# A change to a kernel

A Trainium2 kernel in raw Bass. Each change is traced through the code before it is run; then its result is given, and at the end why.

## The inputs

From the reference program:

~~~python
kernel_name = 'mk_adaln_d2_jaxref_r8_4f40ed'
~~~

The reference program's inputs, by name, type and shape:

~~~text
L0_attn_x: float32 [16, 512, 128]
L0_attn_w_attn: float32 [128, 384]
L0_attn_w_proj: float32 [128, 128]
L0_ffn_W_r: float32 [128, 128]
L0_ffn_W_k: float32 [128, 128]
L0_ffn_W_v: float32 [128, 128]
L0_ffn_mu_r: float32 [128]
L0_ffn_mu_k: float32 [128]
L0_c: float32 [16, 128]
L0_wmod: float32 [128, 768]
L1_attn_Wq: float32 [128, 128]
L1_attn_Wk: float32 [128, 128]
L1_attn_Wv: float32 [128, 128]
L1_attn_Wg: float32 [128, 128]
L1_attn_Wo: float32 [128, 128]
L1_attn_gn_w: float32 [128]
L1_attn_gn_b: float32 [128]
L1_ffn_Wqkv: float32 [384, 128]
L1_ffn_bqkv: float32 [384]
L1_ffn_Wo: float32 [128, 128]
L1_ffn_bo: float32 [128]
L1_ffn_g1: float32 [128]
L1_ffn_be1: float32 [128]
L1_ffn_g2: float32 [128]
L1_ffn_be2: float32 [128]
L1_ffn_Wg: float32 [8, 128]
L1_ffn_W1: float32 [8, 128, 512]
L1_ffn_b1: float32 [8, 512]
L1_ffn_W2: float32 [8, 512, 128]
L1_ffn_b2: float32 [8, 128]
L1_c: float32 [16, 128]
L1_wmod: float32 [128, 768]
~~~

## The kernel

This version passes the check below. Parts that the changes do not touch are left out, as marked.

~~~python
from contextlib import ExitStack
import concourse.bass as bass
from concourse import mybir
F32 = mybir.dt.float32
I32 = mybir.dt.int32
U32 = mybir.dt.uint32
ALU = mybir.AluOpType
ACT = mybir.ActivationFunctionType
AX = mybir.AxisListType
B, T, C = 16, 512, 128
P = 128
TPB = T // P
NT = B * TPB
# ... lines 14 to 18 left out
E, DF = 8, 512
FC = DF // P
SLOTS = 71
CAP = B * T + P
TO, RS, MR, XO, GO = P, P + 1, P + 2, P + 3, 2 * P + 3
ROW = 3 * P + 3
NEG = -2.0 ** 100
PE_ = P + E
ds = bass.ds
# ... lines 28 to 36 left out
        sb = lambda n, s, d=F32: ctx.enter_context(nc.sbuf_tensor(n, s, d))
        sem = lambda n: ctx.enter_context(nc.semaphore(n))
# ... lines 39 to 164 left out
                def link(ins):
                    count[0] += 1
                    ins.then_inc(chain, 1)
                    v.wait_ge(chain, count[0])
# ... lines 169 to 203 left out
def finish_stats_vector(v, K, var_ready, std_ready, rstd_ready, part=0, n=slice(0, NT)):
# ... lines 205 to 219 left out
def finish_stats_scalar(act, K, var_ready, std_ready, rstd_ready, part=0, n=slice(0, NT)):
# ... lines 221 to 226 left out
def attention(nc, A, K, layer):
# ... lines 228 to 231 left out
    K.cleared = sorted(nc.released_uncleared_semaphores)
    with ExitStack() as ctx:
        sb = lambda n, s, d=F32: ctx.enter_context(nc.sbuf_tensor(f"a{layer}_{n}", s, d))
        sem = lambda n: ctx.enter_context(nc.semaphore(f"a{layer}_{n}"))
        pb = lambda n: ctx.enter_context(nc.psum_tensor(f"a{layer}_{n}", [P, 512], F32))
        pS = [pb(f"pS{c}") for c in range(3)]
        pR, pT, pQ, pI, pO = pb("pR"), pb("pT"), pb("pQ"), pb("pI"), pb("pO")
# ... lines 239 to 244 left out
        R = sb("R", [P, H, J])
# ... lines 246 to 265 left out
        half_done, tab_in = sem("half_done"), sem("tab_in")
        xn_ready, xn_T, hT_ready = sem("xn_ready"), sem("xn_T"), sem("hT_ready")
        qkv_ps, v_ready, e_ready, qk_ready = sem("qkv_ps"), sem("v_ready"), sem("e_ready"), sem("qk_ready")
        ones_set, relu_done = sem("ones_set"), sem("relu_done")
# ... lines 270 to 281 left out
        def tile(t, n):
            return t[:, ds(n, 1), :].rearrange("p a f -> p (a f)")
# ... lines 284 to 510 left out
        def pe_batch(pe, b, last=False, first=False):
# ... lines 512 to 531 left out
        def act_batch(act, b, half, last=False, more=True):
# ... lines 533 to 554 left out
        def vec_batch(v, b, last=False):
            for t in range(TPB):
                before, out, done = near(b, t, -1), near(b, t, -3), near(b, t, -4)
# ... lines 558 to 579 left out
        def pool_batch(pool, b, half, last=False):
# ... lines 581 to 589 left out
        with nc.Block() as block:
# ... lines 591 to 686 left out
            def _(sp):
                if layer == 0:
# ... lines 689 to 696 left out
                    sp.dma_start(K.w1[:, :, DF + FC:], A["L1_ffn_b2"].rearrange("(a e) f -> a e f", a=1)
                                 .to_broadcast([P, E, P])).then_inc(tab_in, 16)
                    sp.wait_ge(tab_in, 10 * 16)
                if layer == 1:
                    by_batch = A["xs"].rearrange("(t p b) f -> b p t f", p=P, t=TPB)
                    by_group = A["xs"].rearrange("(g n p) f -> g p n f", p=P, n=4)
                    with sp.Fori(0, B - 1) as b:
                        sp.wait_ge(x_done, 4 * b + 4)
                        sp.dma_start(by_batch[ds(b, 1), :, :, :].rearrange("o p t f -> (o p) t f"),
                                     K.X[:, ds(4 * b, 4), :]).then_inc(x_out, 16)
                    for t in range(TPB):
                        sp.wait_ge(x_done, 4 * (B - 1) + t + 1)
                        sp.dma_start(by_batch[B - 1, :, t, :], K.X[:, 4 * (B - 1) + t, :]).then_inc(x_out, 16)
                        if t == 0:
                            sp.wait_ge(x_out, 16 * B)
                            for g in range(4):
                                sp.dma_start(K.X[:, 4 * g:4 * g + 4, :], by_group[g]).then_inc(x_back, 16)
# ... lines 714 to 716 left out
def token_shift_ffn(nc, A, K):
    with ExitStack() as ctx:
        sb = lambda n, s, d=F32: ctx.enter_context(nc.sbuf_tensor(f"f_{n}", s, d))
        sem = lambda n: ctx.enter_context(nc.semaphore(f"f_{n}"))
        pb = lambda n: [ctx.enter_context(nc.psum_tensor(f"f_{n}{i}", [P, 512], F32)) for i in range(2)]
        pT, pK, pR, pV = pb("pT"), pb("pK"), pb("pR"), pb("pV")
# ... lines 723 to 740 left out
        def act_normalise(act, b):
            for t in range(TPB):
                wait(act, xn_T, 4 * b - 3 + t)
                act.activation(xn[:, t, :], K.X[:, ds(4 * b + t, 1), :].rearrange("p a f -> p (a f)"), ACT.Identity,
                               bias=K.nmr[:, ds(4 * b + t, 1)], scale=K.rstd[:, ds(4 * b + t, 1)]).then_inc(xn_ready, 1)
        def act_h(act, b, p):
            act.wait_ge(xn_T, 4 * b + 4)
            wait(act, xr_ready, b - 1)
            act.activation(h[:, p, 1:T + 1], pT[p][:, :], ACT.Identity, bias=K.mod[:, SB0, ds(b, 1)],
                           scale=K.mod[:, CB0, ds(b, 1)]).then_inc(h_ready, 1)
        def pe_h(pe, b, p):
            for t in range(TPB):
# ... lines 753 to 755 left out
                pe.transpose(pT[p][:, t * P:(t + 1) * P], xn[:, t, :], K.ident[:, :]).then_inc(xn_T, 1)
        def pool_diff(pool, b, p):
            pool.wait_ge(h_ready, b + 1)
            wait(pool, xr_ready, b - 1)
            pool.tensor_tensor(d[:, p, :], h[:, p, 1:T + 1], h[:, p, 0:T], ALU.subtract).then_inc(d_ready, 1)
        def vec_mix(v, b, p):
            v.wait_ge(d_ready, b + 1)
            wait(v, k_ps, b - 1)
            v.scalar_tensor_tensor(out=xk[:, p, :], in0=d[:, p, :], scalar=K.cols[:, MU_K:MU_K + 1],
                                   in1=h[:, p, 0:T], op0=ALU.mult, op1=ALU.add).then_inc(xk_ready, 1)
            wait(v, r_ps, b - 1)
            v.scalar_tensor_tensor(out=xr[:, p, :], in0=d[:, p, :], scalar=K.cols[:, MU_R:MU_R + 1],
                                   in1=h[:, p, 0:T], op0=ALU.mult, op1=ALU.add).then_inc(xr_ready, 1)
# ... lines 769 to 797 left out
        def vec_gate(v, b, p):
# ... lines 799 to 801 left out
            v.tensor_tensor(vm[:, p, :], pV[p][:, :], sg[:, p, :], ALU.mult).then_inc(vm_ready, 1)
# ... lines 803 to 809 left out
        def pe_rows(pe):
            pe.wait_ge(prep_set, 2)
            for e in range(E):
                at = 32 * (e % 4)
# ... lines 814 to 834 left out
        def vec_columns(v):
# ... lines 836 to 841 left out
            for i, to in enumerate((BQ, BK)):
                v.tensor_tensor(K.cols[:, to:to + 1], K.cols[:, to:to + 1], bias_ps[i][:, 0:1], ALU.subtract).then_inc(prep_done, 1)
            v.tensor_scalar(K.cols[:, BVO:BVO + 1], bias_ps[2][:, 0:1], -1.0, None, ALU.mult).then_inc(prep_done, 1)
# ... lines 845 to 857 left out
        def there(b):
            return not isinstance(b, int) or 0 <= b < B
# ... lines 860 to 877 left out
        def vec_step(v, s, p):
            if there(s + 1):
                vec_mix(v, s + 1, 1 - p)
            if there(s - 1):
                vec_gate(v, s - 1, 1 - p)
            if there(s - 2):
                vec_stats(v, s - 2)
            if there(s - 1):
                vec_residual(v, s - 1, 1 - p)
# ... lines 887 to 889 left out
        def run(e, step, between=None):
            step(e, 0, 0)
            if between:
                between(e)
            step(e, 1, 1)
            with e.Fori(1, B // 2 - 2) as i:
                step(e, 2 * i, 0)
                step(e, 2 * i + 1, 1)
            for s in range(B - 4, B + 1):
                step(e, s, s % 2)
        with nc.Block() as block:
# ... lines 901 to 927 left out
            def _(pool):
                pool.tensor_copy(be1[:, :], K.cols[:, BE1:BE1 + 1].to_broadcast([P, P])).then_inc(prep_set, 1)
                pool.tensor_scalar(wg1[:, :], K.wg8[:, :], K.cols[:, G1:G1 + 1], None, ALU.mult).then_inc(prep_set, 1)
                b2 = K.w1[:, :, DF + FC:]
                pool.wait_ge(rstd_ready, 2)
                pool.tensor_tensor(b2, b2, K.rows[:, 1, :].unsqueeze(1).to_broadcast([P, E, P]), ALU.add).then_inc(b2_done, 1)
# ... lines 934 to 942 left out
def attend_and_route(nc, A, K, slot_row, expert, out):
    G = NT // 4
    left = sorted(set(nc.released_uncleared_semaphores) - set(K.cleared))
    UG, RG, VG = 7, 6, 5
    with ExitStack() as ctx:
        sb = lambda n, s, d=F32: ctx.enter_context(nc.sbuf_tensor(f"m_{n}", s, d))
        sem = lambda n: ctx.enter_context(nc.semaphore(f"m_{n}"))
        pb = lambda n: ctx.enter_context(nc.psum_tensor(f"m_{n}", [P, 512], F32))
        pT, pq, pk, pS, pO = (pb(n) for n in ("pT", "pq", "pk", "pS", "pO"))
# ... lines 952 to 961 left out
        U, S = sb("U", [P, 4 * UG, P]), sb("S", [P, 4 * RG, ROW])
# ... lines 963 to 970 left out
        x_in = [sem(f"x_in{g}") for g in range(G)]
# ... lines 972 to 980 left out
        before, ones, steps = (sb(n, [P, P]) for n in ("before", "ones", "steps"))
        tie, caps, ids = sb("tie", [P, E]), sb("caps", [P, E]), sb("ids", [P, NT])
        c8, ubn = K.c8, sb("ubn", [P, 4, 6])
        uln, umv, pick, raw = sb("uln", [P, 8]), sb("umv", [P, 16, 2]), sb("pick", [P, 8, E]), sb("raw", [P, 16, E])
        gb = sb("gb", [P, P])
        best, posf = sb("best", [P, 8]), sb("posf", [P, 8])
# ... lines 987 to 995 stand in the diff
        ln_ready, uln_ready = sem("ln"), sem("uln")
        chain, hot_ready, pos_ps, pos_read, dest_ready = (sem("chain"), sem("hot_ready"), sem("pos_ps"), sem("pos_read"),
# ... lines 998 to 1004 stand in the diff
        over = lambda row: row.unsqueeze(1).to_broadcast([P, 4, P])
        by_e = lambda t, n: t.unsqueeze(2).to_broadcast([P, n, E])
        ring = lambda g: slice(4 * (g % RG), 4 * (g % RG) + 4)
        pair = lambda r: span(r, RG)
# ... lines 1009 to 1018 left out
        def vec_x_var(v, part, n):
            mean0, m20, mean1, m21 = (K.bn[:, n, i] for i in (1, 2, 4, 5))
            v.tensor_tensor(K.diff[:, n], mean0, mean1, ALU.subtract).then_inc(var_ready, 1)
            v.tensor_tensor(K.var[:, n], m20, m21, ALU.add).then_inc(var_ready, 1)
            v.wait_ge(var_ready, 5 * part + 2)
            v.scalar_tensor_tensor(out=K.std[:, n], in0=K.diff[:, n], scalar=P / 4.0, in1=K.diff[:, n],
                                   op0=ALU.mult, op1=ALU.mult).then_inc(var_ready, 1)
# ... lines 1026 to 1028 left out
        def vec_x_offset(v, part, n):
            v.wait_ge(std_ready, part + 1)
            v.wait_ge(var_ready, 5 * part + 5)
            v.scalar_tensor_tensor(out=K.nmr[:, n], in0=K.diff[:, n], scalar=-0.5, in1=K.rstd[:, n],
                                   op0=ALU.mult, op1=ALU.mult).then_inc(rstd_ready, 1)
        def act_xn(act, g):
            wait(act, h1_ready, g)
            wait(act, rstd_ready, sum(1 for _, lo, hi in PARTS.values() if g >= lo))
            for t in range(4):
                act.activation(xn[:, t, :], K.X[:, ds(4 * g + t, 1), :].rearrange("p a f -> p (a f)"), ACT.Identity,
                               bias=K.nmr[:, ds(4 * g + t, 1)], scale=K.rstd[:, ds(4 * g + t, 1)]).then_inc(xn_ready, 1)
        def pool_scale(pool, g):
# ... lines 1041 to 1043 left out
            pool.tensor_tensor(U[:, held(g), :], xn[:, :, :], over(K.tab[:, 1, :]), ALU.mult).then_inc(h1_ready, 1)
# ... lines 1045 to 1058 left out
        def act_hT(act, g):
            act.wait_ge(h_T, g + 1)
            wait(act, v_ps, g)
            act.activation(hT[:, :], pT[:, :], ACT.Copy).then_inc(hT_ready, 1)
        def pe_qk(pe, g):
            pe.wait_ge(hT_ready, g + 1)
            wait(pe, q_ready, g)
            pe.matmul(pq[:, :], K.W[:, W_FQ, :], hT[:, :], start=True, stop=True).then_inc(q_ps, 1)
            wait(pe, kc_ready, g)
            pe.matmul(pk[:, :], K.W[:, W_FK, :], hT[:, :], start=True, stop=True).then_inc(k_ps, 1)
# ... lines 1069 to 1076 left out
        def act_q(act, g):
            act.wait_ge(q_ps, g + 1)
            wait(act, s_ps, g - 1)
            act.activation(qT[:, g % 2, :], pq[:, :], ACT.Identity, bias=K.cols[:, BQ:BQ + 1]).then_inc(q_ready, 1)
        def act_k(act, g):
# ... lines 1082 to 1084 left out
            act.activation(kc[:, g % 2, :], pk[:, :], ACT.Identity, bias=K.cols[:, BK:BK + 1]).then_inc(kc_ready, 1)
# ... lines 1086 to 1091 left out
        def act_v(act, g):
# ... lines 1093 to 1095 left out
            act.activation(v_[:, g % VG, :, :], pv, ACT.Copy).then_inc(v_ready, 1)
        def pe_scores(pe, g):
# ... lines 1098 to 1100 left out
            wait(pe, hot_ready, (g - 3) // 2)
# ... lines 1102 to 1105 left out
            for t in range(4):
                for c in range(4):
                    at = t * P + 32 * c
# ... lines 1109 to 1112 left out
        def vec_max(v, g):
            v.wait_ge(s_ps, g + 1)
            v.tensor_reduce(mx[:, :], pS[:, :].rearrange("p (a s) -> p a s", s=32), AX.X, ALU.max).then_inc(mx_ready, 1)
        def vec_shift(v, g):
            v.wait_ge(mx_ready, g + 1)
            wait(v, ex_ready, g)
            v.tensor_tensor(sm[:, :, :], pS[:, :].rearrange("p (a s) -> p a s", s=32),
                            mx[:, :].unsqueeze(2).to_broadcast([P, 16, 32]), ALU.subtract).then_inc(sm_ready, 1)
        def act_exp(act, g):
            act.wait_ge(sm_ready, g + 1)
            wait(act, pn_ready, g)
            act.activation(flat(ex), flat(sm), ACT.Exp, scale=float(FD) ** -0.5).then_inc(ex_ready, 1)
        def vec_total(v, g):
            v.wait_ge(ex_ready, g + 1)
            wait(v, rc_ready, g)
            v.tensor_reduce(sm_sum[:, :], ex[:, :, :], AX.X, ALU.add).then_inc(sum_ready, 1)
        def vec_reciprocal(v, g):
# ... lines 1130 to 1132 left out
            wait(v, hot_ready, (g - 2) // 2)
            v.reciprocal(rc, sm_sum[:, :]).then_inc(rc_ready, 1)
        def vec_probs(v, g):
            v.wait_ge(rc_ready, g + 1)
            wait(v, pc_ready, g)
            v.tensor_tensor(pn[:, :, :], ex[:, :, :], rc.unsqueeze(2).to_broadcast([P, 16, 32]),
                            ALU.mult).then_inc(pn_ready, 1)
# ... lines 1140 to 1151 left out
        def pe_values(pe, g):
# ... lines 1153 to 1155 left out
            for t in range(4):
                for hd in range(FH):
                    at = t * P + 32 * hd
# ... lines 1159 to 1162 left out
        def act_o(act, g):
            act.wait_ge(o_ps, g + 1)
            wait(act, w_ps, g)
            act.activation(oT[:, :], pO[:, :], ACT.Identity, bias=K.cols[:, BVO:BVO + 1]).then_inc(oT_ready, 1)
        def pe_out(pe, g):
            pe.wait_ge(oT_ready, g + 1)
            pe.wait_ge(v_ready, min(g + 4, G))
# ... lines 1170 to 1174 left out
        def vec_u(v, g):
            v.wait_ge(w_ps, g + 1)
            v.wait_ge(h_ready, g + 1)
            if g >= RG:
                v.wait_ge(rows_out[g % RG], 64 * (g // RG))
            v.tensor_tensor(S[:, ring(g), 0:P], pU[:, :, 0:P], U[:, held(g), :], ALU.add).then_inc(u_ready, 1)
        def vec_logits(v, g):
            v.wait_ge(w_ps, g + 1)
            v.wait_ge(v_ready, g + 1)
            wait(v, hot_ready, g // 2 - 1)
            v.tensor_tensor(raw[:, 4 * (g % 4):4 * (g % 4) + 4, :], pU[:, :, P:], v_[:, g % VG, :, P:], ALU.add)\
             .then_inc(lg_ready, 1)
        def vec_stats(v, g):
            v.wait_ge(u_ready, g + 1)
# ... lines 1189 to 1201 stand in the diff
            wait(act, rstd_done, r)
            act.activation(uln[:, 0:n], umv[:, half(r), 1], ACT.Ln, bias=K.eps[:, 0:1]).then_inc(uln_ready, 1)
            act.wait_ge(uln_ready, r + 1)
            act.activation(S[:, pair(r), RS], uln[:, 0:n], ACT.Exp, scale=-0.5).then_inc(rstd_done, 1)
        def vec_choose(v, link, r):
            n = tiles(r)
            ties = tie[:, :].unsqueeze(1).to_broadcast([P, n, E])
# ... lines 1209 to 1212 left out
            v.wait_ge(sm_ready, min(2 * r + 5, G))
            if r == G // 2 - 1:
                link(v.memset(hot[:, :, 5:9], 0.0))
            v.scalar_tensor_tensor(out=S[:, pair(r), MR], in0=umv[:, half(r), 0], scalar=-1.0, in1=S[:, pair(r), RS],
                                   op0=ALU.mult, op1=ALU.mult).then_inc(mr_done, 1)
# ... lines 1218 to 1224 left out
            v.tensor_tensor_scan(upto[:, :, :].rearrange("p e n -> p (e n)"), reset[:, :, :].rearrange("p e n -> p (e n)"),
                                 hot[:, :, :].rearrange("p e n -> p (e n)"), 0.0, ALU.mult, ALU.add).then_inc(hot_ready, 1)
        def pe_rank(pe, r):
            pe.wait_ge(hot_ready, r + 1)
            wait(pe, pos_read, r)
            if r == 0:
                pe.wait_ge(tab_in, 5 * 16)
                pe.wait_ge(ones_set, 1)
            pe.matmul(pos, before[:, :], hot[:, :, 1:9], start=True, stop=False)
            pe.matmul(pos, ones[:, :], upto[:, :, 0:8], start=False, stop=True).then_inc(pos_ps, 1)
        def vec_dest(v, link, r):
            n, at = tiles(r), 4 * (groups(r)[0] % 2)
            v.wait_ge(pos_ps, r + 1)
            wait(v, hot_ready, r + 1)
            v.tensor_tensor(pick[:, 0:n, :], pos[:, :, 0:n].rearrange("p e n -> p n e"),
                            hot[:, :, 1:1 + n].rearrange("p e n -> p n e"), ALU.mult).then_inc(pos_read, 1)
            v.wait_ge(pos_read, r + 1)
            link(v.tensor_reduce(posf[:, 0:n], pick[:, 0:n, :], AX.X, ALU.add))
            for g in groups(r):
                if g >= 4:
                    v.wait_ge(rows_out[(g - 4) % RG], 64 * ((g - 4) // RG + 1))
# ... lines 1246 to 1254 stand in the diff
                pool.wait_ge(place_done, g + 1)
                pool.wait_ge(rstd_done, unit(g) + 1)
                pool.wait_ge(mr_done, unit(g) + 1)
                pool.wait_ge(u_ready, g + 1)
                pool.wait_ge(xb_in[g % RG], 16 * (g // RG + 1))
                pool.wait_ge(gate_in[g % RG], 16)
            at = 4 * (g % 2) + t
# ... lines 1262 to 1267 stand in the diff
            return 0 <= g < G
        def pe_step(pe, s):
            if there(s):
                pe_scores(pe, s)
# ... lines 1272 to 1280 left out
            if even(s - 4) and s < G:
# ... lines 1282 to 1284 left out
        def act_step(act, s):
# ... lines 1286 to 1294 left out
            if s == G - 1 or s == G:
                act_rstd(act, s - 9)
            if there(s - 1):
                act_o(act, s - 1)
            if there(s + 3):
# ... lines 1300 to 1305 stand in the diff
                act_rstd(act, s - 9)
            if 0 <= s < E:
# ... lines 1308 to 1316 stand in the diff
                    v.wait_ge(x_in[g], 16)
                for n in range(4 * g, 4 * g + 4):
                    tile_stats(v, K, K.X, n, stats)
        def vec_step(v, s, link):
            if there(s - 2):
                vec_u(v, s - 2)
                vec_logits(v, s - 2)
                vec_stats(v, s - 2)
            if even(s - 5) and s < G:
                vec_dest(v, link, (s - 5) // 2)
            if there(s):
                vec_max(v, s)
                vec_shift(v, s)
            if there(s - 2):
                vec_var(v, s - 2)
            x_stats(v, s)
            if s in PARTS:
                v.wait_ge(stats, 4 * (PARTS[s][2] - 2))
                vec_x_var(v, *part_of(s))
            if even(s - 4) and s < G:
                vec_choose(v, link, (s - 4) // 2)
            if there(s):
                vec_total(v, s)
                vec_reciprocal(v, s)
                vec_probs(v, s)
                vec_transpose(v, s)
            if s in PARTS:
                vec_x_offset(v, *part_of(s))
            if s == G or s == G + 1:
                vec_dest(v, link, s - 10)
            if G - 1 <= s <= G + 1:
                vec_choose(v, link, s - 9)
            if s == G + 1:
                vec_dest(v, link, s - 9)
        def pool_step(pool, s):
            if s >= G - 4:
                if there(s - 5):
                    pool_row(pool, s - 5, 0)
                pool.wait_ge(s_ps, min(s + 1, G))
                if there(s + 3):
                    pool_xb(pool, s + 3)
                if there(s - 5):
                    pool_row(pool, s - 5, 1)
                    pool.wait_ge(o_ps, min(s, G))
                    pool_row(pool, s - 5, 2)
                    pool.wait_ge(w_ps, min(s, G - 1))
# ... lines 1363 to 1380 left out
        def run(e, step, before={}):
            for s in range(-4, G + 5):
                if s in before:
                    before[s]()
                step(e, s)
# ... lines 1386 to 1392 stand in the diff
                xs = A["xs"].rearrange("(g n p) f -> g p n f", p=P, n=4)
                for g in range(4, G):
                    sp.dma_start(K.X[:, 4 * g:4 * g + 4, :], xs[g]).then_inc(x_in[g], 16)
                sp.dma_start(before[:, :], A["k_before"]).then_inc(tab_in, 16)
                sp.dma_start(caps[:, :], A["k_caps"]).then_inc(tab_in, 16)
                sp.dma_start(steps[:, :], A["k_steps"]).then_inc(tab_in, 16)
                sp.dma_start(tie[:, :], A["k_tie"]).then_inc(tab_in, 16)
                sp.dma_start(ids[:, :], A["k_ids"]).then_inc(tab_in, 16)
                def sp_xb(sp, g):
                    sp.wait_ge(xb_ready, g + 1)
                    if g >= RG:
                        sp.wait_ge(rows_out[g % RG], 64 * (g // RG))
                    sp.dma_start(S[:, ring(g), XO:GO], K.X[:, 4 * g:4 * g + 4, :]).then_inc(xb_in[g % RG], 16)
                def sp_step(sp, s):
                    if there(s + 2):
                        sp_kx(sp, s + 2)
                    if there(s - 2):
                        sp_xb(sp, s - 2)
# ... lines 1411 to 1422 stand in the diff
            @block.tensor
            def _(pe):
                run(pe, pe_step)
# ... lines 1426 to 1444 stand in the diff
            def _(v):
                count = [0]
                def link(ins):
                    count[0] += 1
                    ins.then_inc(chain, 1)
                    v.wait_ge(chain, count[0])
                v.tensor_tensor(gb[:, :], K.rows[:, 3, :], K.tab[:, 2, :], ALU.mult).then_inc(gate_done, 1)
                def set_tables():
                    v.wait_ge(tab_in, 5 * 16)
# ... lines 1454 to 1470 stand in the diff
                link(v.tensor_scalar(fill_t[:, :], fill_i[:, :], 7, 7, ALU.logical_shift_right, ALU.logical_shift_left))
                link(v.tensor_copy(fill, fill_t[:, :]))
                link(v.tensor_tensor_scan(ends, ones[:, 0:E], fill, 0.0, ALU.mult, ALU.add))
                link(v.tensor_scalar(spare, fill, -1.0, float(CAP), ALU.mult, ALU.add))
                link(v.tensor_tensor(beyond, ends.unsqueeze(1).to_broadcast([P, SLOTS, E]),
                                     steps[:, 0:SLOTS].unsqueeze(2).to_broadcast([P, SLOTS, E]), ALU.is_le))
# ... lines 1477 to 1486 stand in the diff
            @block.gpsimd
            def _(pool):
                pool.tensor_copy(mask[:, :], K.mask[:, :]).then_inc(mask_ready, 1)
# ... lines 1490 to 1497 stand in the diff
        sem = lambda n: ctx.enter_context(nc.semaphore(f"x_{n}"))
        pT, pA, pB, pZ = (banks[2 * i:2 * i + 2] for i in range(4))
        keys, probs = (t[:, :, :, :].rearrange("p i h n -> p (i h n)") for t in (K.kx, K.ax))
        part = lambda t, at, n, w: t[:, at:at + n * w].rearrange("p (n w) -> p n w", w=w)
        W1 = DF + FC + P
        w1, hT, yT = part(keys, 0, 4, W1), part(keys, 4 * W1, 2, DF), part(keys, 4 * W1 + 2 * DF, 2, P)
        yn, o, yb, u, tm = (part(probs, at * P, n, P) for at, n in ((0, 6), (6, 4), (10, 4), (14, 8), (22, 2)))
# ... lines 1505 to 1511 stand in the diff
        yb_ready, u_ready, bn_ready, mv_ready, sd_ready, rs_ready, tm_ready, o_ready = (
            sem(n) for n in ("yb_ready", "u_ready", "bn_ready", "mv_ready", "sd_ready", "rs_ready", "tm_ready", "o_ready"))
        half = FC // 2 * P
        token_rows = out.rearrange("b t f -> (b t) f")
        def load_expert(e, j):
            return e.value_load(expert[0:1, j:j + 1], min_val=0, max_val=E - 1)
# ... lines 1518 to 1524 stand in the diff
                sp.wait_ge(place_ready, (j - ROWS) // 4 + 1)
            sp.dma_start(yl[:, j % ROWS, :], A["ys"][ds(at, P), :]).then_inc(y_in[j % ROWS], 16)
        def act_yn(act, j):
            y_arrived(act, j)
            wait(act, y_T, j - 5)
            wait(act, yg_ready, j - 5)
            r = j % ROWS
            act.activation(yn[:, j % 6, :], yl[:, r, 0:P], ACT.Identity, bias=yl[:, r, MR:MR + 1],
                           scale=yl[:, r, RS:RS + 1]).then_inc(yn_ready, 1)
        def pe_T(pe, j):
            pe.wait_ge(yn_ready, j + 1)
            wait(pe, yT_ready, j - 1)
            pe.transpose(pT[j % 2][:, 0:P], yn[:, j % 6, :], K.ident[:, :]).then_inc(y_T, 1)
        def act_yT(act, j):
            act.wait_ge(y_T, j + 1)
            wait(act, h_ps, j - 1)
            act.activation(yT[:, j % 2, :], pT[j % 2][:, 0:P], ACT.Copy).then_inc(yT_ready, 1)
# ... lines 1542 to 1548 left out
        def vec_yg(v, j):
            v.wait_ge(yn_ready, j + 1)
            wait(v, u_ready, j - 3)
            v.tensor_tensor(yb[:, j % 4, :], yn[:, j % 6, :], K.rows[:, 0, :], ALU.mult).then_inc(yg_ready, 1)
        def vec_yb(v, j):
            v.wait_ge(yg_ready, j + 1)
# ... lines 1555 to 1596 left out
        def vec_mv(v, r):
            v.wait_ge(bn_ready, min(4 * r + 4, SLOTS))
# ... lines 1599 to 1602 left out
        def act_sd(act, r):
            act.wait_ge(mv_ready, min(4 * r + 4, SLOTS))
# ... lines 1605 to 1610 left out
        def vec_tm(v, j):
            r, s = j // 4, j % 4
            v.wait_ge(mv_ready, min(4 * r + 4, SLOTS))
            y_arrived(v, j)
            wait(v, o_ready, j - 1)
            v.scalar_tensor_tensor(out=tm[:, j % 2, :], in0=u[:, j % 8, :], scalar=mv[:, r % 2, s, 0:1],
                                   in1=yl[:, j % ROWS, GO:], op0=ALU.subtract, op1=ALU.mult).then_inc(tm_ready, 1)
        def vec_o(v, j):
# ... lines 1619 to 1622 left out
                v.wait_ge(z_out[s], 16 * r)
            v.scalar_tensor_tensor(out=o[:, s, :], in0=tm[:, j % 2, :], scalar=rs[:, r % 2, s:s + 1],
                                   in1=yl[:, j % ROWS, XO:GO], op0=ALU.mult, op1=ALU.add).then_inc(o_ready, 1)
        def pool_places(pool, r):
# ... lines 1627 to 1633 stand in the diff
            pool.indirect_dma_start(out=token_rows, out_offset=bass.IndirectOffsetOnAxis(ap=place[:, j:j + 1], axis=0),
                                    in_=o[:, j % 4, :], in_offset=None, bounds_check=B * T - 1, oob_is_err=False)\
                .then_inc(z_out[j % 4], 16)
        def run_pool(pool):
            pool_places(pool, 0)
            for j in range(SLOTS):
                if j % 4 == 0 and j + 4 < SLOTS:
                    pool_places(pool, j // 4 + 1)
                pool_scatter(pool, j)
            for s in range(4):
                pool.wait_ge(z_out[s], 16 * ((SLOTS + 3 - s) // 4))
        def run_sp(sp):
            for j in range(SLOTS):
                sp_rows(sp, j)
        def run_pe(pe):
# ... lines 1649 to 1651 left out
            for j in range(SLOTS):
                e = load_expert(pe, j)
                if j + 2 < SLOTS:
                    pe_T(pe, j + 2)
                if j + 1 < SLOTS:
                    pe_h(pe, j + 1)
                pe_z(pe, j, e)
# ... lines 1659 to 1669 stand in the diff
                if j + 4 < SLOTS:
                    act_yn(act, j + 4)
                if j + 1 < SLOTS:
                    act_h(act, j + 1)
                if j + 3 < SLOTS:
# ... lines 1675 to 1677 left out
            act_sd(act, (SLOTS - 1) // 4)
        def run_v(v):
# ... lines 1680 to 1682 left out
            for j in range(SLOTS):
# ... lines 1684 to 1697 left out
            vec_mv(v, (SLOTS - 1) // 4)
            vec_rs(v, (SLOTS - 1) // 4)
            for j in range(SLOTS - 4, SLOTS):
# ... lines 1701 to 1703 left out
def constants():
    import numpy as np
    k = {}
    i = np.arange(P)
# ... lines 1708 to 1714 stand in the diff
    k["k_steps"] = np.tile(P * np.arange(P, dtype=np.float32)[None, :], (P, 1))
    k["k_centre"] = (np.eye(P) - (i[:, None] // D == i[None, :] // D) / D).astype(np.float32)
    k["k_blk"] = np.repeat((i[:, None] // D == np.arange(H)[None, :]).astype(np.float32), 9, axis=1)
    inv = (np.float32(1.0) / np.float32(10000.0) ** (np.arange(0, D, 2, dtype=np.float32) / np.float32(D))).astype(np.float32)
    freqs = (np.arange(T, dtype=np.float32)[:, None] * inv[None, :]).astype(np.float32)
    emb = np.concatenate([freqs, freqs], axis=-1)
    cos, sin = np.cos(emb).astype(np.float64), np.sin(emb).astype(np.float64)
    sin[:, :D // 2] *= -1.0
    gam = 1.0 - 2.0 ** (-5.0 - np.arange(H))
    t = np.arange(T)[:, None, None]
# ... lines 1725 to 1742 left out
def build(nc, A, out):
    K = Kept()
    with ExitStack() as ctx:
        sb = lambda n, s, d=F32: ctx.enter_context(nc.sbuf_tensor(n, s, d))
        sem = lambda n: ctx.enter_context(nc.semaphore(n))
        K.X = sb("X", [P, NT, P])
        K.bn, K.diff, K.var, K.std = sb("bn", [P, NT, 6]), sb("diff", [P, NT]), sb("var", [P, NT]), sb("std", [P, NT])
        K.rstd, K.nmr, K.eps = sb("rstd", [P, NT]), sb("nmr", [P, NT]), sb("eps", [P, 1])
        K.ident, K.utri = sb("ident", [P, P]), sb("utri", [P, P])
        K.W = sb("W", [P, 11, P])
        K.wg8, K.cols, K.mod, K.tab = sb("wg8", [P, E]), sb("cols", [P, 10]), sb("mod", [P, 6, B]), sb("tab", [P, 3, P])
        K.gw = sb("gw", [P, P])
        K.bo, K.rows, K.mask = sb("bo", [P, P]), sb("rows", [P, 4, P]), sb("mask", [2, P + 32])
        K.kx, K.ax = sb("kx", [P, 2, FH, 4 * P]), sb("ax", [P, 2, 4, 4 * P])
        K.wv, K.wo, K.c8 = sb("wv", [P, PE_]), sb("wo", [P, PE_]), sb("c8", [P, E])
        K.w1, K.w2 = sb("w1", [P, E, DF + FC + P]), sb("w2", [P, E, FC, P])
        K.x_in = [sem(f"x_in{g}") for g in range(4)]
# ... lines 1760 to 1769 left out
        slot_row, expert = sb("slot_row", [P, SLOTS], I32), sb("expert", [P, SLOTS], I32)
# ... lines 1771 to 1777 left out
def kernel(**inputs):
    import numpy as np
# ... lines 1780 to 1782 left out
    arrays, A = {}, {}
    for name in _INS:
        a = np.ascontiguousarray(inputs[name])
        arrays[f"in_{name}_dram"] = a
        A[name] = nc.dram_tensor(f"in_{name}_dram", a.shape, mybir.dt.from_np(a.dtype), kind="ExternalInput").ap()
    for name, a in constants().items():
# ... lines 1789 to 1795 stand in the diff
    return r.results[0]["out_0_dram"]
~~~

## The check

Each version is built for the chip and then run in the instruction-level simulator with its race detector on. The run must end, and the outputs must be finite and agree with the reference within bounds. A version can fail by a data race, a semaphore race, a deadlock, NaN or inf, wrong values, a read of memory that it has not written, or a refusal by the build. The simulator fills memory that was never written with NaN and refuses most reads of bytes that still belong to an earlier tile.

## Change 1, to the kernel above

~~~diff
--- before.py
+++ after.py
@@ -987,9 +987,10 @@
         hot, upto, reset = (sb(n, [P, E, 9]) for n in ("hot", "upto", "reset"))
         dest = sb("dest", [P, 2, 8], U32)
         filled, count_, fill, ends, spare = (K.X[:, 7, E * i:E * i + E] for i in range(5))
-        fill_i, fill_t, pad_at = (sb(n, [P, E], I32) for n in ("fill_i", "fill_t", "pad_at"))
+        fill_i, fill_t = (sb(n, [P, E], I32) for n in ("fill_i", "fill_t"))
         beyond = K.X[:, 0:5, :].rearrange("p a f -> p (a f)")[:, 0:SLOTS * E].rearrange("p (j e) -> p j e", e=E)
-        pad = K.X[:, 8:12, :].rearrange("p a f -> p (a f)")[:, 0:ROW]
+        more, last = K.X[:, 8:13, :].rearrange("p a f -> p (a f)")[:, 0:SLOTS * E].rearrange("p (j e) -> p j e", e=E), K.X[:, 13, 0:SLOTS]
+        growth, behind, again = sb("growth", [P, E]), sb("behind", [P, 1]), sb("again", [P, SLOTS])
         expf, jump = K.X[:, 5, 0:SLOTS], K.X[:, 6, 0:SLOTS]
         scaled = sem("scaled")
         tab_in = sem("tab_in")
@@ -998,7 +999,7 @@
                                                           sem("dest_ready"))
         var_done, place_done, rstd_done, mr_done, sum_ps = (sem("var_done"), sem("place_done"), sem("rstd_done"),
                                                             sem("mr_done"), sem("sum_ps"))
-        ones_set, pads_out, pads_ready = sem("ones_set"), sem("pads_out"), sem("pads_ready")
+        ones_set, pads_out = sem("ones_set"), sem("pads_out")
         gate_in = [sem(f"gate_in{i}") for i in range(RG)]
         xb_in, rows_out = [sem(f"xb_in{i}") for i in range(RG)], [sem(f"rows_out{i}") for i in range(RG)]
         flat = lambda t: t[:, :, :].rearrange("p a b -> p (a b)")
@@ -1189,13 +1190,18 @@
             wait(v, var_done, 4 * g)
             for t in range(4):
                 v.bn_stats(ubn[:, t, :], S[:, 4 * (g % RG) + t, 0:P]).then_inc(bn_done, 1)
-            v.tensor_copy(S[:, ring(g), TO], ids[:, 4 * g:4 * g + 4]).then_inc(place_done, 1)
         def vec_var(v, g):
             v.wait_ge(bn_done, 4 * g + 4)
             wait(v, uln_ready, g // 2 - 1)
             wait(v, mr_done, g // 2 - 1)
             for t in range(4):
                 v.bn_aggr(umv[:, 4 * (g % 4) + t, :], ubn[:, t, :]).then_inc(var_done, 1)
+        def act_places(act, g):
+            if g == 0:
+                act.wait_ge(tab_in, 5 * 16)
+            if g >= RG:
+                act.wait_ge(rows_out[g % RG], 64 * (g // RG))
+            act.activation(S[:, ring(g), TO], ids[:, 4 * g:4 * g + 4], ACT.Copy).then_inc(place_done, 1)
         def act_rstd(act, r):
             n = tiles(r)
             act.wait_ge(var_done, 4 * groups(r)[-1] + 4)
@@ -1246,9 +1252,6 @@
             v.tensor_copy(dest[:, groups(r)[0] // 2 % 2, at:at + n], posf[:, 0:n]).then_inc(dest_ready, 1)
             if r < G // 2:
                 link(v.tensor_copy(hot[:, :, 0], upto[:, :, 8]))
-        def write_pad(q, e):
-            at = q.value_load(pad_at[0:1, e:e + 1], min_val=0, max_val=E * CAP - P)
-            q.dma_start(A["ys"][ds(at, P), :], pad).then_inc(pads_out, 16)
         def pool_row(pool, g, t):
             if t == 0:
                 pool.wait_ge(dest_ready, unit(g) + 1)
@@ -1262,6 +1265,9 @@
             pool.indirect_dma_start(out=A["ys"], out_offset=bass.IndirectOffsetOnAxis(ap=dest[:, g // 2 % 2, at:at + 1], axis=0),
                                     in_=S[:, 4 * (g % RG) + t, :], in_offset=None, bounds_check=E * CAP - 1, oob_is_err=False)\
                 .then_inc(rows_out[g % RG], 16)
+        def act_pad(act, i):
+            at = i * CAP if i < E else E * CAP + P * (i - E + 1)
+            act.dma_start(A["ys"][at:at + P, :], A["k_pad"]).then_inc(pads_out, 16)
         def act_scale_w1(act, e):
             act.activation(K.w1[:, e, 0:DF], K.w1[:, e, 0:DF], ACT.Identity, scale=K.cols[:, G1:G1 + 1]).then_inc(scaled, 1)
         def there(g):
@@ -1300,6 +1306,8 @@
                 act_hT(act, s + 3)
             if s in PARTS:
                 act_stats(act, *part_of(s))
+            if there(s - 2):
+                act_places(act, s - 2)
             if even(s - 3) and s < G - 1:
                 act_rstd(act, (s - 3) // 2)
             if s == G + 1:
@@ -1308,9 +1316,8 @@
                 act_scale_w1(act, s)
             if 0 <= s < RG:
                 act.dma_start(S[:, ring(s), GO:], K.gw[:, :].unsqueeze(1).to_broadcast([P, 4, P])).then_inc(gate_in[s], 16)
-            if 0 <= s - RG < SLOTS - NT:
-                at = E * CAP + P * (s - RG)
-                act.dma_start(A["ys"][at:at + P, :], A["k_pad"]).then_inc(pads_out, 16)
+            if 0 <= s + 4 < E + SLOTS - NT:
+                act_pad(act, s + 4)
         def x_stats(v, s):
             for g in x_groups.get(s, []):
                 if g >= 4:
@@ -1386,7 +1393,7 @@
         slots_ready = sem("slots_ready")
         bank = [rows_ps[:, 512 * i:512 * i + 512] for i in range(3)]
         expert_pool, expert_sp, expert_pe, expert_act, expert_vec = experts(
-            nc, ctx, A, K, [pT, pq, pk, pO, pS, bank[2], bank[1], bank[0]], S, slot_row, expert, out)
+            nc, ctx, A, K, [pT, pq, pk, pO, pS, bank[2], bank[1], bank[0]], S, slot_row, expert, again, out)
         with nc.Block() as block:
             @block.sync
             def _(sp):
@@ -1411,12 +1418,9 @@
                     if there(s):
                         sp_ax(sp, s)
                 run(sp, sp_step)
-                sp.wait_ge(pads_ready, 3)
-                for e in range(0, E, 2):
-                    write_pad(sp, e)
                 sp.wait_ge(pads_out, 16 * (E + SLOTS - NT))
                 sp.wait_ge(tab_in, 5 * 16)
-                sp.wait_ge(slots_ready, 2)
+                sp.wait_ge(slots_ready, 3)
                 for i in range(RG):
                     sp.wait_ge(rows_out[i], 64 * ((G - 1 - i) // RG + 1))
                 expert_sp(sp)
@@ -1426,19 +1430,16 @@
                 pe.wait_ge(pos_read, 9)
                 pe.matmul(sums, ones[:, :], upto[:, :, 8], start=True, stop=True).then_inc(sum_ps, 1)
                 for ready, n in ((hT_ready, G), (q_ready, G), (kc_ready, G), (oT_ready, G), (u_ready, G), (lg_ready, G),
-                                 (hot_ready, G // 2 + 1), (slots_ready, 2)):
+                                 (hot_ready, G // 2 + 1), (slots_ready, 3)):
                     pe.wait_ge(ready, n)
                 expert_pe(pe)
             @block.scalar
             def _(act):
                 act.preload_act_table_set("natural_log_exp_and_others")
                 run(act, act_step)
-                act.wait_ge(pads_ready, 3)
-                for e in range(1, E, 2):
-                    write_pad(act, e)
                 act.wait_ge(s_ps, G)
                 act.wait_ge(o_ps, G)
-                act.wait_ge(slots_ready, 2)
+                act.wait_ge(slots_ready, 3)
                 act.wait_ge(scaled, E)
                 expert_act(act)
             @block.vector
@@ -1454,17 +1455,12 @@
                     link(v.memset(reset[:, :, :], 1.0))
                     link(v.memset(reset[:, :, 0:1], 0.0))
                     link(v.tensor_copy(hot[:, :, 0], caps[:, :]))
-                def after_step(k):
-                    for g in range(3):
-                        v.wait_ge(xb_in[g], 16)
-                    v.memset(pad, 0.0).then_inc(pads_ready, 1)
-                    v.wait_ge(pads_ready, 1)
-                    v.memset(pad[:, TO:TO + 1], float(B * T)).then_inc(pads_ready, 1)
-                run(v, lambda v, s: vec_step(v, s, link),
-                    before={0: set_tables, 12: lambda: after_step(12)})
+                    link(v.memset(growth[:, E - 1:E], float(2 * E * CAP)))
+                    link(v.tensor_reduce(behind[:, :], before[:, :], AX.X, ALU.add))
+                run(v, lambda v, s: vec_step(v, s, link), before={0: set_tables})
                 v.wait_ge(sum_ps, 1)
                 link(v.tensor_copy(filled, sums))
-                v.tensor_copy(pad_at[:, :], filled).then_inc(pads_ready, 1)
+                link(v.tensor_tensor(growth[:, 0:E - 1], filled[:, 1:E], filled[:, 0:E - 1], ALU.subtract))
                 link(v.scalar_tensor_tensor(out=count_, in0=caps[:, :], scalar=-float(P), in1=filled,
                                             op0=ALU.mult, op1=ALU.add))
                 link(v.tensor_scalar(fill_i[:, :], count_, float(P - 1), None, ALU.add))
@@ -1477,10 +1473,18 @@
                 link(v.tensor_reduce(expf, beyond, AX.X, ALU.add))
                 link(v.tensor_scalar(expf, expf, float(E - 1), None, ALU.min))
                 v.tensor_copy(expert[:, :], expf).then_inc(slots_ready, 1)
+                link(v.tensor_tensor(more, beyond, growth[:, :].unsqueeze(1).to_broadcast([P, SLOTS, E]), ALU.mult))
+                link(v.tensor_reduce(last, more, AX.X, ALU.add))
+                link(v.tensor_scalar(last, last, filled[:, 0:1], float(-P), ALU.add, ALU.add))
                 link(v.tensor_tensor(beyond, beyond, spare.unsqueeze(1).to_broadcast([P, SLOTS, E]),
                                      ALU.mult))
                 link(v.tensor_reduce(jump, beyond, AX.X, ALU.add))
-                v.tensor_tensor(slot_row[:, :], jump, steps[:, 0:SLOTS], ALU.add).then_inc(slots_ready, 1)
+                link(v.scalar_tensor_tensor(out=jump, in0=jump, scalar=float(P), in1=steps[:, 0:SLOTS], op0=ALU.add,
+                                            op1=ALU.add))
+                v.tensor_tensor(slot_row[:, :], jump, last, ALU.min).then_inc(slots_ready, 1)
+                link(v.tensor_tensor(last, jump, last, ALU.subtract))
+                link(v.tensor_scalar(last, last, behind[:, 0:1], float(P), ALU.add, ALU.is_ge))
+                v.tensor_scalar(again[:, :], last, float(B * T), None, ALU.mult).then_inc(slots_ready, 1)
                 v.wait_ge(s_ps, G)
                 v.wait_ge(o_ps, G)
                 expert_vec(v)
@@ -1490,8 +1494,9 @@
                 pool.memset(ones[:, :], 1.0).then_inc(ones_set, 1)
                 clear_semaphores(pool, left)
                 run(pool, pool_step)
+                pool.wait_ge(slots_ready, 3)
                 expert_pool(pool)
-def experts(nc, ctx, A, K, banks, yl, slot_row, expert, out):
+def experts(nc, ctx, A, K, banks, yl, slot_row, expert, again, out):
     ROWS = 20
     with ExitStack():
         sb = lambda n, s, d=F32: ctx.enter_context(nc.sbuf_tensor(f"x_{n}", s, d))
@@ -1505,7 +1510,7 @@
         place = sb("place", [P, SLOTS], U32)
         bn, mv = sb("bn", [P, 4, 6]), sb("mv", [P, 2, 4, 2])
         sd, rs = sb("sd", [P, 4]), sb("rs", [P, 2, 4])
-        yg_ready, yn_ready, place_ready = sem("yg_ready"), sem("yn_ready"), sem("place_ready")
+        yg_ready, yn_ready, place_ready, to_ready = sem("yg_ready"), sem("yn_ready"), sem("place_ready"), sem("to_ready")
         y_in, z_out = [sem(f"y_in{s}") for s in range(ROWS)], [sem(f"z_out{s}") for s in range(4)]
         y_T, yT_ready, w1_ready, h_ps, h_act, h_vec, z_ps = (
             sem(n) for n in ("y_T", "yT_ready", "w1_ready", "h_ps", "h_act", "h_vec", "z_ps"))
@@ -1518,7 +1523,7 @@
         def y_arrived(e, j):
             e.wait_ge(y_in[j % ROWS], 16 * (j // ROWS + 1))
         def sp_rows(sp, j):
-            at = sp.value_load(slot_row[0:1, j:j + 1], min_val=0, max_val=E * CAP + P * (SLOTS - NT - 1))
+            at = sp.value_load(slot_row[0:1, j:j + 1], min_val=0, max_val=E * CAP + P * (SLOTS - NT))
             wait(sp, yn_ready, j - ROWS + 1)
             wait(sp, o_ready, j - ROWS + 1)
             if j >= ROWS:
@@ -1627,7 +1632,10 @@
             n, at = min(4, SLOTS - 4 * r), 4 * r % ROWS
             for j in range(4 * r, 4 * r + n):
                 y_arrived(pool, j)
-            pool.tensor_copy(place[:, 4 * r:4 * r + n], yl[:, at:at + n, TO]).then_inc(place_ready, 1)
+            to = yl[:, at:at + n, TO]
+            pool.tensor_tensor(to, to, again[:, 4 * r:4 * r + n], ALU.add).then_inc(to_ready, 1)
+            pool.wait_ge(to_ready, r + 1)
+            pool.tensor_copy(place[:, 4 * r:4 * r + n], to).then_inc(place_ready, 1)
         def pool_scatter(pool, j):
             pool.wait_ge(o_ready, j + 1)
             pool.wait_ge(place_ready, j // 4 + 1)
@@ -1659,11 +1667,13 @@
         def run_act(act):
             for j in range(3):
                 act_w1(act, j)
-            for j in range(4):
-                act_yn(act, j)
+            act_yn(act, 0)
             act_yT(act, 0)
+            act_yn(act, 1)
             act_yT(act, 1)
             act_h(act, 0)
+            act_yn(act, 2)
+            act_yn(act, 3)
             for j in range(SLOTS):
                 if j + 2 < SLOTS:
                     act_yT(act, j + 2)
@@ -1708,7 +1718,7 @@
     k["k_ident"] = np.eye(P, dtype=np.float32)
     k["k_utri"] = (i[:, None] <= i[None, :]).astype(np.float32)
     k["k_before"] = (i[:, None] < i[None, :]).astype(np.float32)
-    k["k_caps"] = np.tile((CAP // P * np.arange(E, dtype=np.float32))[None, :], (P, 1))
+    k["k_caps"] = np.tile((CAP // P * np.arange(E, dtype=np.float32) + 1)[None, :], (P, 1))
     k["k_pad"] = np.zeros((P, ROW), np.float32)
     k["k_pad"][:, TO] = B * T
     k["k_mean"] = (np.eye(P) - 1.0 / P).astype(np.float32)
@@ -1789,7 +1799,7 @@
         arrays[f"in_{name}_dram"] = a
         A[name] = nc.dram_tensor(f"in_{name}_dram", a.shape, mybir.dt.from_np(a.dtype), kind="ExternalInput").ap()
     A["xs"] = nc.dram_tensor("xs", (B * T, C), F32, kind="Internal").ap()
-    A["ys"] = nc.dram_tensor("ys", (E * CAP + (SLOTS - NT) * P, ROW), F32, kind="Internal").ap()
+    A["ys"] = nc.dram_tensor("ys", (E * CAP + (SLOTS - NT + 1) * P, ROW), F32, kind="Internal").ap()
     out = nc.dram_tensor("out_0_dram", (B, T, C), F32, kind="ExternalOutput").ap()
     build(nc, A, out)
     r = _run(nc, [arrays], core_ids=[0])
~~~

### Trace

1. The diff by hunk.
 - Allocations: `pad_at` and `pad` go. `more` (K.X tiles 8 to 12), `last` (K.X tile 13), `growth`, `behind` and `again` arrive.
 - Semaphores: `pads_ready` goes.
 - The TO write moves from `vec_stats` to a new ACT `act_places`, which increments `place_done`.
 - `write_pad` goes and `act_pad` arrives, called for s = -4 to 10.
 - `slots_ready` thresholds go from 2 to 3, and Pool gains that wait.
 - `after_step` goes, and with it the vector waits on `xb_in[0..2]`.
 - Vector tail: computes `growth`, `last`, a clamped `slot_row`, and `again`.
 - Experts: `to_ready`, a larger `max_val`, an in-place add in `pool_places`, and a reordered `run_act` prologue.
 - Constants: `k_caps` gains 1, and `ys` gains 128 rows.

2. Row layout. B·T = 8192, CAP = 8320, CAP//P = 65, so caps is 65e+1. Of the two `pos` matmuls, the one with `ones` sums `upto` over 128 partitions, so expert e starts at 8320e+128. With all 8192 tokens the last row is 8320(e+1)-1, within `E * CAP - 1`. `act_pad` for i<8 fills 8320e to 8320e+127, disjoint from every scattered row. For i = 8 to 14 it fills E*CAP+128 to E*CAP+1023. `ys` has E*CAP+1024 rows. Rows E*CAP to E*CAP+127 stay unwritten. Does a slot read them?

3. Slot arithmetic. `filled` = 8320e+128+n_e. `count_` subtracts 128·caps and gives n_e. `jump` becomes 8320e+128+offset. `last` telescopes: filled[0] + sums of growth - 128 = 8320e+n_e. The minimum moves the final partial tile back so that it ends at the expert's last row. For n_e = 5 it starts at 8320e+5, inside the written pad block. An empty expert adds both its terms together, so the telescoping holds. For a slot past every expert, growth[7] = 133120 makes `last` huge, and `jump` is E*CAP+128+128(j-total). With total at least 64 and j at most 70 this is E*CAP+128 to E*CAP+896. The unwritten block is never read, and E*CAP+896 equals the new `max_val`. All integers are exact in fp32.

4. Repeated rows. `behind` sums i<j over j, giving 127-i. With d = jump-last, the test d+127-i >= 128 marks rows i<d. Exactly those were read by the tile before, or are pads. Adding 8192 makes their place at least 8192, above the bound 8191, so the scatter skips them. Each token lands once; wrong values find no footing here.

5. `act_places`. `ids` is covered by `tab_in` 80, which is five DMAs. At g>=6 it waits `rows_out[g % RG]` for the ring slot. At s=8, g=6 needs group 0's rows; their `rstd_done` comes from ACT at s=3 and `dest_ready` from Vector at s=5, both earlier. At s=17, g=15 needs group 9, whose unit 4 is likewise done by s=13. No cycle appears. Pool still waits `place_done` g+1, and Copy on [P,4] is legal on ScalarE.

6. Pads. s+4 runs 0 to 14, fifteen DMAs, total 240. SP waits 16*(8+7) = 240. They share one semaphore, but only its final total is waited on, so no intermediate value is used.

7. Removed `xb_in` waits. Does Vector now overwrite K.X while `sp_xb` still reads it? In `vec_dest`, for g>=4, Vector waits `rows_out[(g - 4) % RG]` at 64*((g-4)//RG+1). For g = 4 to 7 this covers groups 0 to 3, and Pool issued those rows only after `xb_in` reached 16. That orders X tiles 0 to 15 ahead of `filled`, `more` and `last`. The ACT reads of those tiles feed U and the same rows. ACT and SP lose `pads_ready`, but `slots_ready` 3 comes later in Vector's program.

8. Pool expert side. `again` is written before the third `slots_ready`, and Pool waits 3. `to` is added in place, `to_ready` r+1 is awaited, and the copy increments `place_ready`. SP reloads slot j only after `place_ready` (j-20)//4+1, so the add is covered too. At r=17, n=3 and columns 68 to 70 exist. Semaphore count is one out, one in.

9. ACT prologue: yn(0), yT(0), yn(1), yT(1), h(0), yn(2), yn(3). The loop's first `pe_T` is j=2, so T(0), T(1) and h(0) belong to the PE prologue, whose lines are left out. On the printed lines yT(1) needs only yn(1), and yT(2) comes after yn(2).

10. Vector tail, neighbours. `link` makes every read-after-write safe through `last` and `jump`. `growth` columns 0 to 6 are linked before `more`. One pair has no link: `v.tensor_tensor(slot_row[:, :], jump, last, ALU.min).then_inc(slots_ready, 1)` reads `last`, and the very next instruction, `link(v.tensor_tensor(last, jump, last, ALU.subtract))`, writes the same 71 columns. No `v.wait_ge` stands between them. Is some other wait in force? `link` waits only after its own instruction, and the chain wait before covers `jump`, not the minimum.

11. Weight of that pair. Both run on Vector, a FIFO queue, and the Trainium skill says the next op does not start until the pipe empties, but that this drain is no visibility fence. It measures stale read-after-write and does not speak of a same-engine overwrite after a read. The kernel itself waits for this case. `vec_total` waits `rc_ready` g before rewriting `sm_sum`, whose printed reader is Vector's own reciprocal. `act_rstd` waits `rstd_done` r before rewriting `uln`. `vec_tm` waits `o_ready` j-1 before rewriting `tm`. `vec_var` waits `mr_done` for `umv`. In the old tail, `expert` was copied from `expf` without a link, but `expf` was not written again; likewise `filled` after `pad_at`. So the new overwrite of `last` is the only unguarded one found among the printed lines.

12. Other tail pairs. `again` reads `last` after a link, and nothing rewrites it. The `expert` copy reads `expf`, untouched after. The linked multiply overwrites `beyond` after the linked `more`. The new operands are fp32 SBUF with legal [P,1] or immediate scalars.

13. Weighing. Layout, clamping, duplicates, pads and removed waits all close. The open place is the overwrite of `last` directly behind an unawaited read. It lies on every schedule, but it fails only if the detector counts same-engine overwrites, as the kernel's own guards suggest. The values would stay right in FIFO order. The forecast leans slightly to a reported data race on `last`, with a pass close behind.

Verdict before the run: it fails with a data race (chance of passing: 49 in 100).

### Result

The version passed the check. It also gave the right result on a Trainium2 chip.

## Why change 1 passed

A near version failed with a data race:

~~~text
RaceCondition: Single-core race (core 0)
WRITE(out_0_dram) without proper synchronization with prior op WRITE(out_0_dram) that updates x_z_out2 to 32, but this WRITE only waited on x_z_out2 >= 16 since its last clear or decrement (8 increments before that are not counted). Both are SDMA packets (numbered per (queue, engine) ring, over the whole run, in the order their producers registered them): prior is packet #70 on SWDGE queue 0 (qPoolDynamic) engine 11; current is packet #71 on SWDGE queue 0 (qPoolDynamic) engine 0: different SDMA engines of one queue, and nothing but a waited semaphore orders packets across engines. Remedy: wait [cut]
[cut]
~~~

From that version to this one (the hunks that bear on the fault; 4 others are left out):

~~~diff
--- before.py
+++ after.py
@@ -991,5 +991,5 @@
         beyond = K.X[:, 0:5, :].rearrange("p a f -> p (a f)")[:, 0:SLOTS * E].rearrange("p (j e) -> p j e", e=E)
         more, last = K.X[:, 8:13, :].rearrange("p a f -> p (a f)")[:, 0:SLOTS * E].rearrange("p (j e) -> p j e", e=E), K.X[:, 13, 0:SLOTS]
-        growth = sb("growth", [P, E])
+        growth, behind, again = sb("growth", [P, E]), sb("behind", [P, 1]), sb("again", [P, SLOTS])
         expf, jump = K.X[:, 5, 0:SLOTS], K.X[:, 6, 0:SLOTS]
         scaled = sem("scaled")
@@ -1457,4 +1457,5 @@
                     link(v.tensor_copy(hot[:, :, 0], caps[:, :]))
                     link(v.memset(growth[:, E - 1:E], float(2 * E * CAP)))
+                    link(v.tensor_reduce(behind[:, :], before[:, :], AX.X, ALU.add))
                 run(v, lambda v, s: vec_step(v, s, link), before={0: set_tables})
                 v.wait_ge(sum_ps, 1)
@@ -1482,4 +1483,7 @@
                                             op1=ALU.add))
                 v.tensor_tensor(slot_row[:, :], jump, last, ALU.min).then_inc(slots_ready, 1)
+                link(v.tensor_tensor(last, jump, last, ALU.subtract))
+                link(v.tensor_scalar(last, last, behind[:, 0:1], float(P), ALU.add, ALU.is_ge))
+                v.tensor_scalar(again[:, :], last, float(B * T), None, ALU.mult).then_inc(slots_ready, 1)
                 v.wait_ge(s_ps, G)
                 v.wait_ge(o_ps, G)
@@ -1491,6 +1495,7 @@
                 clear_semaphores(pool, left)
                 run(pool, pool_step)
+                pool.wait_ge(slots_ready, 3)
                 expert_pool(pool)
-def experts(nc, ctx, A, K, banks, yl, slot_row, expert, out):
+def experts(nc, ctx, A, K, banks, yl, slot_row, expert, again, out):
     ROWS = 20
     with ExitStack():
@@ -1506,5 +1511,5 @@
         bn, mv = sb("bn", [P, 4, 6]), sb("mv", [P, 2, 4, 2])
         sd, rs = sb("sd", [P, 4]), sb("rs", [P, 2, 4])
-        yg_ready, yn_ready, place_ready = sem("yg_ready"), sem("yn_ready"), sem("place_ready")
+        yg_ready, yn_ready, place_ready, to_ready = sem("yg_ready"), sem("yn_ready"), sem("place_ready"), sem("to_ready")
         y_in, z_out = [sem(f"y_in{s}") for s in range(ROWS)], [sem(f"z_out{s}") for s in range(4)]
         y_T, yT_ready, w1_ready, h_ps, h_act, h_vec, z_ps = (
@@ -1628,5 +1633,8 @@
             for j in range(4 * r, 4 * r + n):
                 y_arrived(pool, j)
-            pool.tensor_copy(place[:, 4 * r:4 * r + n], yl[:, at:at + n, TO]).then_inc(place_ready, 1)
+            to = yl[:, at:at + n, TO]
+            pool.tensor_tensor(to, to, again[:, 4 * r:4 * r + n], ALU.add).then_inc(to_ready, 1)
+            pool.wait_ge(to_ready, r + 1)
+            pool.tensor_copy(place[:, 4 * r:4 * r + n], to).then_inc(place_ready, 1)
         def pool_scatter(pool, j):
             pool.wait_ge(o_ready, j + 1)
~~~

The easiest place to break was the scatter to `out`. Clamping with `slot_row = min(jump, last)` moves an expert's last tile back, so it holds token rows that the preceding tile also holds. Without a mask, both slots scatter to the same rows of `token_rows`. `pool_scatter` waits only for `o_ready` and `place_ready`, and `vec_o` waits for `z_out[s]` of the same residue, four slots back. Adjacent slots' scatters are therefore unordered.

The near version's message shows this. The prior write raises `x_z_out2` to 32, which is slot 6's scatter, while the current one had waited only for 16. The current one is likely slot 7's; the message does not name it. The rule, that only a waited semaphore orders packets across engines, is in the message and in the Trainium skill's page on DMA.

This version marks rows with d + 127 - i >= 128, that is i < d, in `again` as 8192. `pool.tensor_tensor(to, to, again[:, 4 * r:4 * r + n], ALU.add)` lifts their place to 8192 or more. `bounds_check=B * T - 1, oob_is_err=False` then drops them, so each token row is written once. `pool.wait_ge(slots_ready, 3)` orders the mask before Pool's read, and `to_ready` orders the add before the copy.

The trace in hindsight. Step 10 rightly found that no wait stands between the two instructions. Steps 11 and 13 went wrong: they took `ALU.min` reading `last`, followed by `link(v.tensor_tensor(last, jump, last, ALU.subtract))`, for a likely race. The pair is a read followed by an overwrite on one in-order Vector queue. The stale data that the Trainium skill's Vector page measures is a read after a write, and step 11 said so itself. It then inferred the detector's rule from the kernel's own waits before such overwrites, but a wait in the code does not show that the detector requires it. That page does not state that an overwrite after a read is safe in general; the pass and the chip run show only that this pair gave no fault.

Step 4's arithmetic is right and closes the real place, but it asked only about wrong values. It did not say that two in-flight scatters to one row of `out` would be a DMA race even with equal data, which is what `again` removes. The slot-to-slot waits, `z_out[j % 4]` against slots j and j+1, showed it. The other counts hold: 15 pads, 240, and `max_val` E*CAP+896.

To carry over. When a change lets tiles overlap and their rows are scattered by DMA, check that repeated rows are dropped or that the scatters are ordered by a waited semaphore, even if the data are equal. Do not treat the pass of this one pair as evidence that an overwrite after a read on Vector will not be reported.
